# Three light graph-convolution layers and two GraphSAGE layers with normalisation

A Trainium2 kernel in raw Bass, and a series of changes to it. Each change is traced through the code, then its result is given.

Each of five layers walks 2018 items of 128 edges in 126 chunks of 16 and a tail of two. The Pool engine copies a chunk's source indices from `src_x` (layer 0) or `src_t` into one of four slots of `index`, then issues one indirect gather per item from the layer's table into the ring `msg`, which holds eight chunks. The Tensor engine multiplies each gathered item with a one-hot matrix built by the Vector engine, and the Vector engine adds the sums from PSUM into `nodes`. The Scalar and Sync queues write finished planes of `nodes` to the next layer's table, while the Scalar engine clears planes for reuse. Semaphores order all of this: `idx_ready` counts index copies, `landed` gathers, `items_done` matmuls, `bank_free` additions and `layer_in` table writes.

## The inputs

The reference program's inputs, by name, type and shape:

~~~text
x: float32 [15625, 64]
src: int32 [250000]
dst: int32 [250000]
edge_weight: float32 [250000]
L1_gnn_W_self1: float32 [64, 64]
L1_gnn_W_neigh1: float32 [64, 64]
L1_gnn_b1: float32 [64]
L1_gnn_W_self2: float32 [64, 64]
L1_gnn_W_neigh2: float32 [64, 64]
L1_gnn_b2: float32 [64]
~~~

## The kernel

This version passes the check below. Parts that the changes do not touch are left out, as marked.

~~~python
from contextlib import ExitStack
import numpy as np
import concourse.bass as bass
from concourse import mybir
F32 = mybir.dt.float32
I32 = mybir.dt.int32
U16 = mybir.dt.uint16
BF16 = mybir.dt.bfloat16
ALU = mybir.AluOpType
ACT = mybir.ActivationFunctionType
AX = mybir.AxisListType
P = 128
N, D, E = 15625, 64, 250000
LIGHT, SAGE = 3, 2
LAYERS = LIGHT + SAGE
EPS = 1e-5
SB = 2
BN = SB * P
NB = -(-N // BN)
G = NB * SB
WHOLE = N // P
NPAD = G * P
ROWS = -(-E // P)
FULL = E // P
LAST = E - FULL * P
CH = 16
EXTRAS, HEAD = 64, 128
ITEMS = ROWS + EXTRAS
CHUNKS = ITEMS // CH
TAIL = ITEMS - CHUNKS * CH
SETS = -(-ITEMS // P)
SLOTS = SETS * P
RING = 128
RCH = RING // CH
IDX = 4
HOTS = 8
LOOKAHEAD = 4
BANKS = 4
LOADS = 4
COUNT_P, COUNT_F = 125, E // 125
COLUMNS = (CHUNKS + 1) * CH
COUNTS = EXTRAS + 2
DVE_COUNTS = 40
EXTRAS_AT = 6
BUFS = 4
NOWHERE = 1 << 20
DB = 4
STEPS = G // DB
Q = 4
LEAD = 6
PART = [0, 48, 88, 112, G]
assert HEAD == P and EXTRAS == P // 2 and NB - 1 <= EXTRAS and HEAD % CH == 0
assert CHUNKS % 2 == 0 and 0 < TAIL < LOOKAHEAD and TAIL % 2 == 0 and EXTRAS_AT < RCH
assert CHUNKS == 4 * STEPS + 2 and STEPS % 2 == 1 and CHUNKS == 4 * (STEPS - 1) + LEAD
XNODES = 3
TOTAL = 2
def used(q):
    return sum(CH if c < CHUNKS else TAIL for c in range(q, CHUNKS + 1, RCH)) * 16
def build_program(nc, x, src, dst, edge_weight, w_self1, w_neigh1, b1, w_self2, w_neigh2, b2, out):
    table = [x] + [nc.dram_tensor(f"table{l}", (NPAD, D), F32, kind="Internal").ap() for l in range(1, LAYERS)]
    table_p = [None] + [t.rearrange("(p g) d -> p g d", p=P) for t in table[1:]]
    edges = nc.dram_tensor("edges", (ROWS, 3 * P), I32, kind="Internal").ap()
    edges_a = edges.rearrange("r (a e) -> r a e", a=3)
    by_block = nc.dram_tensor("by_block", (3 * E, 1), I32, kind="Internal").ap()
    by_block_a = by_block.rearrange("(a e) o -> a (e o)", a=3)
    ctx = ExitStack()
    with ctx:
        def sb(name, shape, dt=F32):
            return ctx.enter_context(nc.sbuf_tensor(name, shape, dt))
        def ps(name, shape, dt=F32):
            return ctx.enter_context(nc.psum_tensor(name, shape, dt))
        def sem(name):
            return ctx.enter_context(nc.semaphore(name))
        nodes = sb("nodes", [P, 4, G, D])
        degree = sb("degree", [P, G])
        src_t = sb("src_t", [P, SLOTS], U16)
        edge_t = sb("edge_t", [P, SLOTS, 2])
        item_regs = sb("item_regs", [1, SLOTS], U16)
        index = sb("index", [P, IDX, CH], I32)
        edge_c = sb("edge_c", [P, 2, CH, 2])
        msg = sb("msg", [P, RING, D + 1])
        hot = sb("hot", [P, HOTS, BN])
        ident = sb("ident", [P, P])
        ones = sb("ones", [P, P])
        zero = sb("zero", [P, 1])
        weights = sb("weights", [P, 2, 2, 2 * D])
# ... lines 87 to 121 left out
        at += 3 * P
        src_x = room[:, at:at + SLOTS // 2].bitcast(U16)
        assert at + SLOTS // 2 <= G * D
        rows = nodes[:, 0, :, :].rearrange("p g d -> p (g d)")[:, 0:3 * SLOTS].bitcast(I32).rearrange(
# ... lines 126 to 165 left out
        cleared = sem("cleared")
        layer_in = sem("layer_in")
        idx_ready = sem("idx_ready")
        landed = [sem(f"landed{q}") for q in range(RCH)]
        cols_in = sem("cols_in")
# ... lines 171 to 173 left out
        deg_added, summed = sem("deg_added"), sem("summed")
        paced = sem("paced")
        centred, squared, var_set, std_set, normed = (sem(n) for n in ("centred", "squared", "var_set", "std_set", "normed"))
        own_ready, self_turned, self_copied, self_done, self_out = (
# ... lines 178 to 183 left out
        def steps(eng, body):
            with eng.Fori(0, STEPS // 2) as two:
                body(two * 2, 0)
                body(two * 2 + 1, 1)
            body(STEPS - 1, 0)
        def if_unsorted(eng):
            eng.wait_ge(order_known, 1)
            return eng.If(eng.value_load(unsorted_i[0:1, 0:1], min_val=0, max_val=E) > 0)
        def each_row(eng, body):
            with eng.Fori(0, FULL) as r:
                body(r, P)
            body(FULL, LAST)
        @block.sync
        def _(sp):
# ... lines 198 to 200 left out
            def load_rows(a, list_, signal):
                head = min(HEAD, P)
                sp.dma_start(rows[:, a, 0, :], list_[0:head * P].rearrange("(p e) -> p e", e=P)).then_inc(signal, 16)
                sp.dma_start(rows[EXTRAS:P, a, 1, :], list_[HEAD * P:(HEAD + P - EXTRAS) * P].rearrange("(p e) -> p e", e=P)).then_inc(signal, 16)
                r0, r1 = 2 * P - EXTRAS, (SETS - 1) * P - EXTRAS
                sp.dma_start(rows[:, a, 2:SETS - 1, :], list_[r0 * P:r1 * P].rearrange("(k p e) -> p k e", p=P, e=P)).then_inc(signal, 16)
                sp.dma_start(rows[0:FULL - r1, a, SETS - 1, :], list_[r1 * P:FULL * P].rearrange("(r e) -> r e", e=P)).then_inc(signal, 16)
                sp.dma_start(rows[FULL - r1:FULL - r1 + 1, a, SETS - 1, 0:LAST],
                             list_[FULL * P:E].rearrange("(r e) -> r e", r=1)).then_inc(signal, 16)
# ... lines 210 to 220 left out
            with if_unsorted(sp):
                def load(r, n):
                    for a, arr in enumerate((src, dst, edge_weight.bitcast(I32))):
                        sp.wait_ge(row_sorted, r + 1)
                        at = bass.ds(r * P, n)
                        sp.dma_start(edge_e[0:n, a:a + 1], arr[at].rearrange("(p o) -> p o", o=1)).then_inc(edge_in, 16)
                each_row(sp, load)
# ... lines 228 to 246 left out
            for l in range(LAYERS):
                for q in range(Q):
                    if l == LIGHT - 1:
                        sp.wait_ge(normed, q + 1)
                        sp.dma_start(table_p[LIGHT][:, PART[q]:PART[q + 1], :],
                                     nodes[:, TOTAL, PART[q]:PART[q + 1], :]).then_inc(layer_in, 16)
                    if l == LIGHT:
                        sp.wait_ge(hidden_ready, PART[q + 1] // DB)
                        sp.dma_start(table_p[LIGHT + 1][:, PART[q]:PART[q + 1], :],
                                     nodes[:, XNODES, PART[q]:PART[q + 1], :]).then_inc(layer_in, 16)
                    if l == LIGHT + 1:
                        sp.wait_ge(normed, Q + q + 1)
                        g0, g1 = PART[q], min(PART[q + 1], WHOLE)
                        sp.dma_start(out[g0 * P:g1 * P, :].rearrange("(g p) d -> p g d", p=P),
                                     nodes[:, TOTAL, g0:g1, :]).then_inc(out_done, 16)
            sp.dma_start(out[WHOLE * P:N, :], nodes[0:N - WHOLE * P, TOTAL, WHOLE, :]).then_inc(out_done, 16)
            sp.wait_ge(out_done, 16 * (Q + 1))
            sp.wait_ge(layer_in, 16 * Q * (LAYERS - 1))
        @block.gpsimd
        def _(pool):
            for a, fill in enumerate((0, NOWHERE, 0)):
                pool.memset(rows[0:EXTRAS, a, 1, :], 0).then_inc(pads_set, 1)
                pool.memset(rows[:, a, SETS - 1, :], fill).then_inc(pads_set, 1)
            for a, fill in enumerate((0, NOWHERE, 0)):
                pool.memset(tail[:, a, :], fill).then_inc(tail_set, 1)
            pool.memset(nodes[:, XNODES, WHOLE:G, :], 0.0).then_inc(pads_set, 1)
            pool.iota(iota_i, [[1, BN]], base=0, channel_multiplier=0).then_inc(iota_set, 1)
            pool.memset(ident[:, :], 0.0).then_inc(ident_set, 1)
            pool.wait_ge(ident_set, 1)
            pool.affine_select(out=ident[:, :], in_=ident[:, :], compare_op=ALU.not_equal, fill=1.0, base=0,
                               pattern=[[-1, P]], channel_multiplier=1).then_inc(ident_set, 1)
            pool.iota(block_i[:, :], [[BN, NB]], base=0, channel_multiplier=0).then_inc(item_set, 1)
            pool.iota(lane_i[:, :], [[1, 1]], base=1, channel_multiplier=1).then_inc(item_set, 1)
            with if_unsorted(pool):
                pool.memset(before, 0.0).then_inc(before_set, 1)
                pool.wait_ge(before_set, 1)
                pool.affine_select(out=before, in_=before, compare_op=ALU.is_ge, fill=1.0, base=0,
                                   pattern=[[-1, P]], channel_multiplier=1).then_inc(before_set, 1)
                pool.sem_inc(row_sorted, 1)
                def scatter(r, n):
                    pool.wait_ge(placed, r + 1)
                    pool.sem_inc(paced, 1)
                    for a in range(3):
                        pool.indirect_dma_start(by_block, bass.IndirectOffsetOnAxis(place_i[0:n, a:a + 1], axis=0),
                                                edge_e[0:n, a:a + 1], None).then_inc(scattered[a], 16)
                    for a in range(3):
                        pool.wait_ge(scattered[a], r * 16 + 16)
                    pool.sem_inc(row_sorted, 1)
                each_row(pool, scatter)
                pool.wait_ge(resorted, 16 * 21)
            def index_column(layer, c, q, j, n=1):
                nc.gpsimd.tensor_copy(index[:, q % IDX, j:j + n], (src_t[:, :] if layer else src_x)[:, bass.ds(c * CH + j, n)]
                                      ).then_inc(idx_ready, 1)
            def gather_chunk(layer, c, q, first=False, n=CH):
                pool.wait_ge(idx_ready, c * CH + (layer * COLUMNS + CH))
                if not first:
                    pool.wait_ge(items_done, c * CH + (layer * ITEMS + CH - RING + HOTS))
                if n == CH and not (first and q < IDX - 1):
                    before = (q + 1 - IDX) % RCH
                    pool.wait_ge(landed[before], (c + 1 - IDX - before) * (16 * CH // RCH) + (layer * used(before) + 16 * CH))
                pool.sem_inc(paced, 1)
                for j in range(n):
                    pool.indirect_dma_start(msg[:, q * CH + j, 0:D], None, table[layer],
                                            bass.IndirectOffsetOnAxis(index[:, q % IDX, j:j + 1], axis=0)
                                            ).then_inc(landed[q], 16)
                    if n == CH:
                        index_column(layer, c + 1, q + 1, j)
            for l in range(LAYERS):
                if l:
                    pool.wait_ge(layer_in, l * Q * 16)
                else:
                    pool.wait_ge(src_tab, 1)
                for j in range(CH):
                    index_column(l, 0, 0, j)
                for q in range(RCH):
                    if l == 0 and q == EXTRAS_AT:
                        pool.wait_ge(edges_out, 64)
                        pool.wait_ge(extra_known, 1)
                        pool.sem_inc(paced, 1)
                        pool.indirect_dma_start(extra, None, edges, bass.IndirectOffsetOnAxis(extra_row[:, :], axis=0)).then_inc(extra_in, 16)
                    if l == 0 and q == RCH - 1:
                        pool.wait_ge(src_tab, 2 * SETS // 4 + 2)
                    gather_chunk(l, q, q, first=True)
                with pool.Fori(1, CHUNKS // RCH) as turn:
                    for q in range(RCH):
                        gather_chunk(l, turn * RCH + q, q)
                for c in range(CHUNKS // RCH * RCH, CHUNKS):
                    gather_chunk(l, c, c % RCH)
                gather_chunk(l, CHUNKS, CHUNKS % RCH, n=TAIL)
                if l >= LIGHT:
                    half = l - LIGHT
                    if half == 0:
                        pool.wait_ge(degrees_known, 1)
                    pool.wait_ge(bank_free, (l + 1) * ITEMS + BANKS)
                    def means(n, h):
                        pool.wait_ge(mean_turned, n + (half * STEPS + 1))
                        gs = bass.ds(n * DB, DB)
                        pool.tensor_tensor(mean[:, h, :].rearrange("p (g d) -> p g d", g=DB), nodes[:, half, gs, :],
                                           rdeg[:, gs].unsqueeze(2).to_broadcast([P, DB, D]), ALU.mult).then_inc(mean_ready, 1)
                    steps(pool, means)
        @block.tensor
        def _(pe):
            pe.wait_ge(falls_set, 1)
            nc.tensor.matmul(stage[2][:, 0:2], ones[:, :], falls[:, :], start=True, stop=True).then_inc(falls_sum, 1)
            with if_unsorted(pe):
                pe.wait_ge(sort_count, 1)
                nc.tensor.matmul(stage[0][:, 0:NB + 1], ones[:, :], count[:, 0:NB + 1], start=True, stop=True).then_inc(ranked, 1)
                pe.wait_ge(before_set, 2)
                def rank_edges(r, n):
                    pe.wait_ge(inside_set, r + 1)
                    nc.tensor.matmul(stage[0][0:n, 0:NB], before[0:n, 0:n], inside[0:n, :], start=True, stop=True)
                    nc.tensor.matmul(stage[1][:, 0:NB], ones[0:n, :], inside[0:n, :], start=True, stop=True).then_inc(ranked, 1)
                each_row(pe, rank_edges)
            pe.wait_ge(ident_set, 2)
            for four in range(2 * SETS // 4):
                if four % (SETS // 4) == 0:
                    pe.wait_ge(src_done, 1 + four // (SETS // 4))
                rows_f = src_f if four < SETS // 4 else high.bitcast(F32)
                if four >= 2:
                    pe.wait_ge(src_tab, four - 1)
# ... lines 367 to 384 left out
            for a in range(4):
                tr = nc.tensor.transpose(stage[1][:, a * EXTRAS:(a + 1) * EXTRAS],
                                         extra[:, 2 * P:3 * P].bitcast(F32) if a == 3 else extra_f[:, a, :], ident[0:EXTRAS, 0:EXTRAS])
            tr.then_inc(extra_T, 1)
            def sum_chunk(layer, width, c, q, n=CH):
                i = c * CH + layer * ITEMS
                if n == CH:
                    pe.wait_ge(landed[q], (c - q) * (16 * CH // RCH) + (layer * used(q) + 16 * CH))
                else:
                    pe.wait_ge(landed[q], layer * used(q) + used(q))
                for j in range(n):
                    if j % 2 == 0:
# ... lines 397 to 402 left out
                    mm.then_inc(items_done, 1)
            def sum_layer(layer, width):
                with pe.Fori(0, CHUNKS // RCH) as turn:
                    for q in range(RCH):
                        sum_chunk(layer, width, turn * RCH + q, q)
                for c in range(CHUNKS // RCH * RCH, CHUNKS):
                    sum_chunk(layer, width, c, c % RCH)
                sum_chunk(layer, width, CHUNKS, CHUNKS % RCH, n=TAIL)
            def turn_self(l, n):
                pe.wait_ge(own_ready, n + (l * STEPS + 1))
                for two in range(DB // 2):
                    tr = nc.tensor.transpose(stage[0][:, two * P:(two + 1) * P], own[:, two * P:(two + 1) * P], ident[:, :])
                tr.then_inc(self_turned, 1)
            def product_self(l, n):
# ... lines 417 to 420 left out
                if l == 1:
                    nc.tensor.matmul(stage[2][:, 0:DB * D], ident[:, :],
                                     nodes[:, TOTAL, bass.ds(n * DB, DB), :].rearrange("p g d -> p (g d)"),
                                     start=False, stop=False)
                for two in range(DB // 2):
# ... lines 426 to 428 left out
            def sage_layer(l, width):
                layer = LIGHT + l
                def step(n, q):
                    for k in range(4):
                        sum_chunk(layer, width, n * 4 + k, q + k)
                    product_self(l, n)
                turn_self(l, 0)
# ... lines 436 to 440 left out
                step(STEPS - 1, (STEPS - 1) % 2 * 4)
                for c in (CHUNKS - 2, CHUNKS - 1):
                    sum_chunk(layer, width, c, c % RCH)
                sum_chunk(layer, width, CHUNKS, CHUNKS % RCH, n=TAIL)
            def dense(l):
                def turn_over(n, h):
                    t = n + l * STEPS
                    pe.wait_ge(mean_ready, t + 1)
                    pe.wait_ge(mean_copied, t + 1)
                    for two in range(DB // 2):
                        tr = nc.tensor.transpose(stage[h][:, two * P:(two + 1) * P], mean[:, h, two * P:(two + 1) * P], ident[:, :])
                    tr.then_inc(mean_turned, 1)
                def product(n, h):
                    t = n + l * STEPS
                    pe.wait_ge(mean_copied, t + 3)
                    pe.wait_ge(dense_out, t + 1)
                    for two in range(DB // 2):
                        mm = nc.tensor.matmul(sums[h][:, two * P:(two + 1) * P], turned[:, h, two * P:(two + 1) * P],
                                              weights[:, l, 1, :], start=True, stop=True)
                    mm.then_inc(dense_done, 1)
# ... lines 461 to 477 left out
        def _(act):
            def node_row(n):
                return nodes[:, n, :, :].rearrange("p g d -> p (g d)")
            def clear(n):
                nc.scalar.activation(node_row(n), zero[:, 0:1].to_broadcast([P, G * D]), ACT.Copy).then_inc(cleared, 1)
            def src_columns(n):
                to = (src_x if n < SETS // 4 else src_t[:, :])
                c = n % (SETS // 4) * 512
                act.wait_ge(src_T, n + 1)
                nc.scalar.activation(to[:, c:c + 512], stage[n % 2][:, :], ACT.Copy).then_inc(src_tab, 1)
            for n in range(2 * SETS // 4):
                src_columns(n)
            for two in range(SETS // 2):
                act.wait_ge(rel_T, two + 1)
                nc.scalar.activation(edge_t[:, two * 2 * P:(two + 1) * 2 * P, :].rearrange("p (k c) a -> p k a c", k=2),
                                     sums[two % BANKS][:, :].rearrange("p (k a c) -> p k a c", k=2, a=2), ACT.Copy).then_inc(tab_done, 1)
            act.wait_ge(regs_T, 1)
            nc.scalar.activation(regs_i, stage[2][0:SETS, 0:P], ACT.Copy).then_inc(regs_copied, 1)
            act.wait_ge(regs_copied, 1)
            act.dma_start(item_regs[0:1, :].rearrange("r (k p) -> r k p", k=SETS), regs_i).then_inc(regs_in, 16)
            act.wait_ge(starts_set, 2)
            for b in range(DVE_COUNTS, NB):
                if b > DVE_COUNTS:
                    act.wait_ge(signed, b - DVE_COUNTS)
                nc.scalar.activation(signs, dst_f, ACT.Sign, bias=starts[0:COUNT_P, b:b + 1], scale=-1.0,
                                     accum_out=below_act[0:COUNT_P, b:b + 1]).then_inc(signed, 1)
            act.wait_ge(extra_T, 1)
            got = stage[1][:, 0:4 * EXTRAS].rearrange("p (a c) -> p a c", a=4)
            at = slice(HEAD, HEAD + EXTRAS)
            nc.scalar.activation(src_x[:, at], got[:, 0, :], ACT.Copy).then_inc(src_tab, 1)
            nc.scalar.activation(src_t[:, at], got[:, 1, :], ACT.Copy).then_inc(src_tab, 1)
            nc.scalar.activation(edge_t[:, at, :].rearrange("p c a -> p a c"), got[:, 2:4, :], ACT.Copy).then_inc(tab_done, 1)
            clear(0)
            act.wait_ge(x_in, 32)
            nc.scalar.activation(node_row(TOTAL), node_row(XNODES), ACT.Copy, scale=float(LIGHT + 2)).then_inc(total_set, 1)
            act.wait_ge(src_tab, 2 * SETS // 4 + 2)
            def norm(n, squares, scale):
                for q in range(Q):
                    gs = slice(PART[q], PART[q + 1])
                    act.wait_ge(centred, n * Q + q + 1)
                    nc.scalar.activation(nodes[:, squares, gs, :], nodes[:, TOTAL, gs, :], ACT.Square).then_inc(squared, 1)
                for q in range(Q):
                    gs = slice(PART[q], PART[q + 1])
                    act.wait_ge(var_set, n * Q + q + 1)
                    nc.scalar.activation(rstd[:, gs], rstd[:, gs], ACT.Sqrt, scale=scale).then_inc(std_set, 1)
            def take_own(l, n):
                if not isinstance(n, int) or n:
                    act.wait_ge(self_turned, n + l * STEPS)
                nc.scalar.activation(own[:, :].rearrange("p (g d) -> p g d", g=DB),
                                     nodes[:, XNODES if l else TOTAL, bass.ds(n * DB, DB), :], ACT.Copy).then_inc(own_ready, 1)
            def copy_self(l, n):
                act.wait_ge(self_turned, n + (l * STEPS + 1))
                nc.scalar.activation(turned[:, 0, 0:DB // 2 * P], stage[0][:, 0:DB // 2 * P], ACT.Copy).then_inc(self_copied, 1)
            def keep_self(l, n):
                act.wait_ge(self_done, n + (l * STEPS + 1))
                nc.scalar.activation(nodes[:, XNODES, bass.ds(n * DB, DB), :],
                                     stage[2][:, 0:DB * D].rearrange("p (g d) -> p g d", g=DB), ACT.Copy).then_inc(self_out, 1)
            def sage_chunks(l):
                take_own(l, 0)
                copy_self(l, 0)
                take_own(l, 1)
                def around(n):
                    keep_self(l, n)
                    copy_self(l, n + 1)
                with act.Fori(0, (STEPS - 3) // 2) as two:
                    around(two * 2)
                    take_own(l, two * 2 + 2)
                    around(two * 2 + 1)
                    take_own(l, two * 2 + 3)
                around(STEPS - 3)
                take_own(l, STEPS - 1)
                around(STEPS - 2)
                keep_self(l, STEPS - 1)
            def dense(l):
                def columns(n, h):
                    act.wait_ge(mean_turned, n + (l * STEPS + 3))
                    nc.scalar.activation(turned[:, h, 0:DB // 2 * P], stage[h][:, 0:DB // 2 * P], ACT.Copy).then_inc(mean_copied, 1)
                def result(n, h):
                    if l == 0:
                        act.wait_ge(dense_out, n + 3)
                        gs = bass.ds(n * DB, DB)
                        nc.scalar.activation(nodes[:, XNODES, gs, :], nodes[:, XNODES, gs, :], ACT.Relu).then_inc(hidden_ready, 1)
                columns(0, 0)
                with act.Fori(0, STEPS // 2) as two:
                    columns(two * 2 + 1, 1)
                    result(two * 2, 0)
                    columns(two * 2 + 2, 0)
                    result(two * 2 + 1, 1)
                result(STEPS - 1, 0)
            for l in range(LAYERS):
                if l == LIGHT + 1:
                    act.wait_ge(layer_in, (LAYERS - 1) * Q * 16)
                if l == LIGHT:
                    act.wait_ge(normed, Q)
                if l >= LIGHT:
                    sage_chunks(l - LIGHT)
                if l == 0:
                    act.wait_ge(bounds_known, 1)
                    act.wait_ge(idx_ready, COLUMNS)
                    clear(1)
                if l in (1, 2):
                    act.wait_ge(summed, l)
                    act.wait_ge(layer_in, l * Q * 16)
                    clear(l - 1)
                if l < LIGHT - 1:
                    for q in range(Q):
                        if q < Q - 1:
                            upto = act.value_load(done_by_i[0:1, PART[q + 1] // SB:PART[q + 1] // SB + 1], min_val=0, max_val=ITEMS)
                            act.wait_ge(bank_free, upto + (l * ITEMS + BANKS))
                        else:
                            act.wait_ge(bank_free, (l + 1) * ITEMS + BANKS)
                        act.dma_start(table_p[l + 1][:, PART[q]:PART[q + 1], :],
                                      nodes[:, l, PART[q]:PART[q + 1], :]).then_inc(layer_in, 16)
                if l == LIGHT - 1:
                    norm(0, XNODES, float((LIGHT + 1) ** 2))
                if l == LIGHT:
                    dense(0)
                if l == LIGHT + 1:
                    dense(1)
                    norm(1, 0, 1.0)
        @block.vector
        def _(dve):
            chained = [0]
            def link(ins):
                chained[0] += 1
                ins.then_inc(dve_chain, 1)
                dve.wait_ge(dve_chain, chained[0])
            nc.vector.memset(ones[:, :], 1.0)
            nc.vector.memset(weights[:, :, :, :], 0.0).then_inc(weights_clear, 1)
            nc.vector.memset(zero[:, :], 0.0)
            nc.vector.memset(degree[:, :], 0.0)
            nc.vector.memset(msg[:, :, D:D + 1], 1.0)
            link(nc.vector.memset(count[:, :], 0.0))
            link(nc.vector.memset(count[0:COUNT_P, NB:NB + 1], float(COUNT_F)))
            dve.sem_inc(items_done, HOTS)
            dve.sem_inc(bank_free, BANKS)
            dve.sem_inc(self_out, 1)
            for ready in (mean_turned, mean_copied, dense_out):
                dve.sem_inc(ready, 2)
            link(nc.vector.memset(falls[:, :], 0.0))
            dve.wait_ge(dst_in, 16)
            link(nc.vector.tensor_copy(dst_f, dst_i))
            dve.sem_inc(starts_set, 1)
            link(nc.vector.tensor_tensor(below[:, 0:COUNT_F - 1], dst_f[:, 0:COUNT_F - 1], dst_f[:, 1:COUNT_F], ALU.is_gt))
            link(nc.vector.tensor_reduce(falls[0:COUNT_P, 0:1], below[:, 0:COUNT_F - 1], AX.X, ALU.max))
            dve.wait_ge(next_in, 16)
            nc.vector.tensor_tensor(falls[0:COUNT_P - 1, 1:2], dst_f[0:COUNT_P - 1, COUNT_F - 1:COUNT_F],
                                    next_dst[0:COUNT_P - 1, :], ALU.is_gt).then_inc(falls_set, 1)
            dve.wait_ge(item_set, 1)
            link(nc.vector.tensor_scalar(starts[:, :], block_i[:, :], -0.5, None, ALU.add))
            dve.sem_inc(starts_set, 1)
            dve.wait_ge(falls_sum, 1)
            link(nc.vector.tensor_reduce(sum_f[:, 0:1], stage[2][:, 0:2], AX.X, ALU.add))
            nc.vector.tensor_copy(unsorted_i[:, :], sum_f[0:1, 0:1]).then_inc(order_known, 1)
            with if_unsorted(dve):
                sorted_ = [0]
                def step(ins, base=None):
                    sorted_[0] += 1
                    ins.then_inc(sort_chain, 1)
                    dve.wait_ge(sort_chain, sorted_[0] if base is None else base + sorted_[0])
                with dve.Fori(1, NB) as b:
                    nc.vector.tensor_scalar(below, dst_f, starts[0:COUNT_P, bass.ds(b, 1)], None, ALU.is_lt, ALU.add,
                                            accum_out=count[0:COUNT_P, bass.ds(b, 1)]).then_inc(sort_chain, 1)
                    dve.wait_ge(sort_chain, b)
                sorted_[0] = NB - 1
                dve.sem_inc(sort_count, 1)
                dve.wait_ge(ranked, 1)
                step(nc.vector.tensor_copy(filled_to, stage[0][:, 0:NB]))
# ... lines 646 to 649 left out
                def place_edges(r, n):
# ... lines 651 to 664 left out
                    step(nc.vector.tensor_copy(place_i[0:n, :], rank[0:n, 0:3]), base)
                    dve.sem_inc(placed, 1)
                    assert sorted_[0] == per_row
                each_row(dve, place_edges)
# ... lines 669 to 683 left out
            for b in range(1, DVE_COUNTS):
                link(nc.vector.tensor_scalar(below, dst_f, float(BN * b), None, ALU.is_lt, ALU.add,
                                             accum_out=count[0:COUNT_P, b:b + 1]))
            dve.sem_inc(counted, 1)
            dve.wait_ge(iota_set, 1)
            nc.vector.tensor_copy(iota_p[:, :], iota_i)
# ... lines 690 to 694 left out
            link(nc.vector.tensor_scalar(extra_row[:, :], extra_at[:, :], 7, None, ALU.arith_shift_right))
            dve.sem_inc(extra_known, 1)
            link(nc.vector.tensor_scalar(extra_rem[:, :], extra_at[:, :], P - 1, None, ALU.bitwise_and))
            link(nc.vector.tensor_scalar(extra_first[:, :], extra_rem[:, :], 0.0, -float(NOWHERE), ALU.is_equal, ALU.mult))
# ... lines 699 to 711 left out
            link(nc.vector.tensor_scalar(extra_f[:, 2, :], extra[:, P:2 * P], extra_first[:, :], None, ALU.subtract))
            dve.sem_inc(extra_done, 1)
            dve.wait_ge(tab_done, SETS // 2 + 1)
            dve.wait_ge(regs_in, 16)
            dve.wait_ge(total_set, 1)
            def columns(layer, chunk, h):
                nc.vector.tensor_copy(edge_c[:, h, :, :], edge_t[:, bass.ds(chunk * CH, CH), :]).then_inc(cols_in, 1)
                dve.wait_ge(cols_in, chunk + (layer * (CHUNKS + 1) + 1))
            def one_hot(j):
                c = edge_c[:, j // CH % 2, j % CH, :]
                nc.vector.tensor_scalar(hot[:, j % HOTS, :], iota_p[:, :], c[:, 0:1], c[:, 1:2],
                                        ALU.is_equal, ALU.mult).then_inc(hot_ready, 1)
            def add_layer(layer, to, degrees):
                width = D + 1 if degrees else D
                def load(c, k):
                    return nc.values_load_multi_w_load_instructions(
                        item_regs[0:1, bass.ds(c * CH + k * LOADS, LOADS)], engines=[mybir.EngineType.DVE],
                        min_val=0, max_val=G - SB,
                        skip_runtime_bounds_check_because="a block's first group is below G by construction")[1]
                def add(i, j, group):
                    if j % 2 == 0:
                        dve.wait_ge(items_done, i + (HOTS + j + 2))
                    dve.wait_ge(bank_free, i + (BANKS + j))
                    got = sums[j % BANKS][:, 0:SB * width].rearrange("p (g d) -> p g d", g=SB)
                    if degrees:
                        d = degree[:, bass.ds(group, SB)]
                        nc.vector.tensor_tensor(d, d, got[:, :, D], ALU.add).then_inc(deg_added, 1)
                    s = (nodes[:, to, bass.ds(group, SB), :] if isinstance(to, int) else
                         nodes[:, bass.ds(to, 1), bass.ds(group, SB), :].rearrange("p l g d -> p (l g) d"))
                    nc.vector.tensor_tensor(s, s, got[:, :, 0:D], ALU.add).then_inc(bank_free, 1)
                def body(turn, last):
                    i = turn * (2 * CH) + layer * ITEMS
                    for j in range(2 * CH):
                        if j % LOADS == 0:
                            groups = load(turn * 2 + j // CH, j % CH // LOADS)
                        ahead = j + LOOKAHEAD
                        if ahead < (2 * CH + TAIL if last else 3 * CH):
                            if ahead % CH == 0:
                                columns(layer, turn * 2 + ahead // CH, ahead // CH % 2)
                            if j % 2 == 0:
                                dve.wait_ge(items_done, i + (ahead + 2))
                            one_hot(ahead)
                        add(i, j, groups[j % LOADS])
                columns(layer, 0, 0)
                for k in range(LOOKAHEAD):
                    one_hot(k)
# ... lines 758 to 761 left out
                for j in range(TAIL):
                    add(CHUNKS * CH + layer * ITEMS, j, groups[j])
                dve.wait_ge(bank_free, (layer + 1) * ITEMS + BANKS)
            with dve.Fori(0, LIGHT - 1) as l:
                dve.wait_ge(cleared, l + 1)
                add_layer(l, l, False)
                nc.vector.tensor_tensor(nodes[:, TOTAL, :, :], nodes[:, TOTAL, :, :],
                                        nodes[:, bass.ds(l, 1), :, :].rearrange("p l g d -> p (l g) d"), ALU.add).then_inc(summed, 1)
                dve.wait_ge(summed, l + 1)
            add_layer(LIGHT - 1, TOTAL, False)
            def totals(l, first, last):
                def total(n, h):
                    dve.wait_ge(dense_done, n + (l * STEPS + 1))
                    gs = bass.ds(n * DB, DB)
                    nc.vector.tensor_tensor(nodes[:, TOTAL if l else XNODES, gs, :], nodes[:, XNODES, gs, :],
                                            sums[h][:, 0:DB * D].rearrange("p (g d) -> p g d", g=DB), ALU.add).then_inc(dense_out, 1)
                with dve.Fori(first // 2, last // 2) as two:
                    total(two * 2, 0)
                    total(two * 2 + 1, 1)
                if last % 2:
                    total(last - 1, 0)
            def norm(n):
                def wide(v, q):
                    return v.unsqueeze(2).to_broadcast([P, PART[q + 1] - PART[q], D])
# ... lines 786 to 819 left out
ARGS = ["x", "src", "dst", "edge_weight", "L1_gnn_W_self1", "L1_gnn_W_neigh1", "L1_gnn_b1",
        "L1_gnn_W_self2", "L1_gnn_W_neigh2", "L1_gnn_b2"]
def kernel(**inputs):
# ... lines 823 to 826 left out
    for name in ARGS:
        a = np.ascontiguousarray(inputs[name])
        arrays[f"in_{name}"] = a
        args.append(nc.dram_tensor(f"in_{name}", a.shape, mybir.dt.from_np(a.dtype), kind="ExternalInput").ap())
    args.append(nc.dram_tensor("out", (N, D), F32, kind="ExternalOutput").ap())
# ... lines 832 to 835 left out
~~~

## The check

Each version is built for the chip and then run in the instruction-level simulator with its race detector on. The run must end, and the outputs must be finite and agree with the reference within bounds. A version can fail by a data race (a PSUM bank conflict among them), a semaphore race, a deadlock, NaN or inf, wrong values, a read of memory that it has not written, or a refusal by the build. The simulator fills memory that was never written with NaN and refuses most reads of bytes that still belong to an earlier tile.

## Change 1, to the kernel above

~~~diff
--- before.py
+++ after.py
@@ -304,8 +304,9 @@
                 if n == CH and not (first and q < IDX - 1):
                     before = (q + 1 - IDX) % RCH
                     pool.wait_ge(landed[before], (c + 1 - IDX - before) * (16 * CH // RCH) + (layer * used(before) + 16 * CH))
-                pool.sem_inc(paced, 1)
                 for j in range(n):
+                    if j > 0:
+                        pool.wait_ge(idx_ready, c * CH + (layer * COLUMNS + 1 + j))
                     pool.indirect_dma_start(msg[:, q * CH + j, 0:D], None, table[layer],
                                             bass.IndirectOffsetOnAxis(index[:, q % IDX, j:j + 1], axis=0)
                                             ).then_inc(landed[q], 16)
~~~

The change removes the `paced` increment from `gather_chunk` and adds a wait on `idx_ready` before each gather of a chunk but the first. Two things are to be checked: whether the gathers stay ordered behind the `items_done` and `landed` waits without the increment, and whether each new `idx_ready` target is reached by `index_column` calls issued before it.

`pool.sem_inc(paced, 1)` itself awaited nothing; the waits on `idx_ready`, `items_done` and `landed` are separate lines ahead of the gather loop. The Trainium skill, "DMA: Bandwidth & Descriptors", states that a DMA's semaphore wait happens on the issuing sequencer before dispatch. The first gather therefore follows whichever of the three waits run in the Pool's stream, and gathers 1 to 15 follow it. With the seed `HOTS` of 8, the `items_done` target requires `c * 16 + 16 - 128` finished items of the layer, which is everything up to chunk `c - 8`, the last user of these `msg` slots. The `landed` target covers chunk `c - 3`, the last user of the `index` slot being refilled.

Copies of chunk 0 are issued at the head of the layer, and those of chunk `c + 1` inside the call for chunk `c`: 16 + 126 * 16 = 2032, which is `COLUMNS`. The head wait already demands `c * CH + (layer * COLUMNS + CH)`. Each new target ends in `1 + j`, at most 16, or 2 in the tail, so it never exceeds a count already reached, and no added wait can park the Pool.

Verdict: it passes the check.

Result: the version passed the check.

## Change 2, to the kernel above

~~~diff
--- before.py
+++ after.py
@@ -573,7 +573,7 @@
                     sage_chunks(l - LIGHT)
                 if l == 0:
                     act.wait_ge(bounds_known, 1)
-                    act.wait_ge(idx_ready, COLUMNS)
+                    act.wait_ge(idx_ready, CHUNKS + 1)
                     clear(1)
                 if l in (1, 2):
                     act.wait_ge(summed, l)
~~~

The change lowers the `idx_ready` count that the Scalar engine awaits before `clear(1)` in the first layer from `COLUMNS` to `CHUNKS + 1`. Two things are to be checked: whether the awaited count implies that `index_column` has finished its last read of `src_x`, and whether the bytes that `clear(1)` writes in `nodes` are needed by no other reader at that point.

In layer 0 each `index_column` reads one column of `src_x` and adds 1 to `idx_ready`; chunk 0 gives 16 and the 126 following chunks give 2016, in all 2032, the value of `COLUMNS`. `CHUNKS + 1` is 127. Seven chunks make 112, and 15 more columns of chunk 7 make 127, so the awaited count vouches for columns 0 to 126. Column 127, the last of chunk 7, and 1904 columns after it are not covered.

`src_x` is cut from `room`, bounded by `assert at + SLOTS // 2 <= G * D` to the size of one plane of `nodes`. `clear(1)` zeroes the whole of plane 1, and the `idx_ready` wait is what holds it back from the index copies; that wait marks the plane as the place of `room`, whose definition is left out. The bytes are therefore still needed: the Pool goes on copying columns throughout layer 0, whose sums await the first clear and not this one, through `dve.wait_ge(cleared, l + 1)`.

Once 127 copies are complete, the Scalar engine may write `nodes` while the Pool reads column 127 from it. Later columns could also be zeroed before they are copied, turning their gathers into fetches of row 0.

Verdict: it fails with a data race.

Result: the version failed with a data race.

~~~text
RaceCondition: Single-core race (core 0)
WRITE(nodes) without proper synchronization with prior op READ(nodes) which is Pool instruction #261, but this WRITE is only synchronized with Pool instructions through #259.
Prior Instruction I-764 :  PL TensorCopy out=[dt.int32@index_set+63:[[64, 128], [1, 1]]] in=[dt.uint16@nodes_set+28767:[[63488, 128], [1, 1]]]  update:S[idx_ready]++1
Current Instruction I-15304 : ACT Activation wait:S[idx_ready]>=127 out=[dt.float32@nodes_set+7936:[[31744, 128], [1, 7936]]] in=[dt.float32@zero_set:[[1, 128], [0, 7936]], 0, 1, 0] func=ActivationFunctionType.Copy  update:S[cleared]++1
~~~

## Change 3, on top of change 1

~~~diff
--- before.py
+++ after.py
@@ -301,6 +301,7 @@
                 pool.wait_ge(idx_ready, c * CH + (layer * COLUMNS + CH))
                 if not first:
                     pool.wait_ge(items_done, c * CH + (layer * ITEMS + CH - RING + HOTS))
+                pool.sem_inc(paced, 1)
                 if n == CH and not (first and q < IDX - 1):
                     before = (q + 1 - IDX) % RCH
                     pool.wait_ge(landed[before], (c + 1 - IDX - before) * (16 * CH // RCH) + (layer * used(before) + 16 * CH))
@@ -578,7 +579,6 @@
                     clear(1)
                 if l in (1, 2):
                     act.wait_ge(summed, l)
-                    act.wait_ge(layer_in, l * Q * 16)
                     clear(l - 1)
                 if l < LIGHT - 1:
                     for q in range(Q):
~~~

The change puts a `paced` increment back into `gather_chunk`, ahead of the `landed` wait, and removes the Scalar engine's `layer_in` wait before `clear(l - 1)`. Two things are to be checked: whether the gathers are ordered behind every wait that protects `msg` and `index`, and whether the DMAs from `nodes[:, l - 1]` into `table_p[l]` have finished reading before `clear(l - 1)` writes.

In `gather_chunk` the waits on `idx_ready`, `items_done` and, for full chunks, `landed` still precede the loop in the Pool's stream. The `paced` increment now sits between the last two and awaits nothing. The first gather follows all of them, and each later gather has its own `idx_ready` wait as well, so `msg` and `index` keep their protection.

In layer 0 the Scalar queue issues four DMAs that read `nodes[:, 0]` into `table_p[1]`, each adding 16 to `layer_in`, 64 in all. At `l` 1 the same queue now awaits only `summed` 1 and then runs `clear(0)`, which zeroes all of that plane. `summed` comes from the Vector engine's addition of plane 0 into `TOTAL`, which awaits `bank_free` and not `layer_in`. Issuing a DMA from the Scalar queue does not complete it: the Trainium skill, "DMA: Bandwidth & Descriptors", makes the full semaphore increment the signal of completion.

With `layer_in` still at 0 as far as the Scalar engine has awaited, even the first DMA, groups 0 to 47, may be reading `nodes` while `clear(0)` writes it. Zeros could reach layer 1's table.

Verdict: it fails with a data race.

Result: the version failed with a data race.

~~~text
RaceCondition: Single-core race (core 0)
WRITE(nodes) without proper synchronization with prior op READ(nodes) that updates layer_in to 16, but this WRITE only waited on layer_in >= 0. The prior op is SDMA packets on HWDGE queue of Activation (qActDynamicHW) engines 0,1,2,3,4,5,6,7,8,9,10,11,12,13,14,15 (#1 on engine 0).
Prior Instruction I-18092 : ACT DMACopy wait:S[bank_free]>=R[Activation_tmp_18089] out=[dt.float32@table1_set:[[7936, 128], [1, 3072]]] in=[dt.float32@nodes_set:[[31744, 128], [1, 3072]]] queue=qActDynamicHW mode=Copy oob_is_err=True cce_op=AluOpType.bypass single_packet=False ant_dge_precooked=True  update:S[layer_in]+=16
[cut]
~~~
